# A change to a kernel

A Trainium2 kernel in raw Bass. Each change is traced through the code before it is run; then its result is given, and at the end why.

## The inputs

From the reference program:

~~~python
kernel_name = 'mk_cond_seq_d1_seqx_r2_4a9d24'
_drawn_inputs = setup_inputs
def setup_inputs(seed: int=0):
    np.random.seed(seed)
    _w = jnp.asarray
    def _rec_inputs():
        import jax
        import jax.numpy as jnp
        _rk = jax.random.key(seed)
        x = 7.22e-05 + 1 * jax.random.normal(jax.random.fold_in(_rk, 1), (2, 2048, 512), jnp.float32)
        _lenS = 2048 - jax.random.randint(jax.random.fold_in(_rk, 7), (2,), 0, max(1, 2048 // 4) + 1, jnp.int32)
        _lenS2 = 2048 - jax.random.randint(jax.random.fold_in(_rk, 8), (2,), 0, max(1, 2048 // 4) + 1, jnp.int32)
        cond_1024 = 0.0061147 + 1.02565 * jax.random.normal(jax.random.fold_in(_rk, 11), (2, 512), jnp.float32)
        return (x, cond_1024)
    x, cond_1024 = _rec_inputs()
    def _L0_cond_setup():
        import jax, jax.numpy as jnp
        import numpy as np
        B, L, D, NH, MLP = (4, 1024, 512, 16, 2048)
        KD = D // NH
        EPS = 1e-05
        def layer_norm(x, scale=None):
            mu = jnp.mean(x, axis=-1, keepdims=True)
            var = jnp.var(x, axis=-1, keepdims=True)
            y = (x - mu) * jax.lax.rsqrt(var + EPS)
            return y * scale if scale is not None else y
        def rotary_pos_emb(x):
            dim, seq = (x.shape[-1], x.shape[-2])
            inv_freqs = 10000.0 ** (-jnp.arange(0, dim, 2, dtype=jnp.float32) / dim)
            grid = jnp.arange(seq, dtype=jnp.float32)[:, None] * inv_freqs[None, :]
            sin = jnp.repeat(jnp.sin(grid), 2, axis=-1)
            cos = jnp.repeat(jnp.cos(grid), 2, axis=-1)
            x1, x2 = (x[..., ::2], x[..., 1::2])
            xs = jnp.stack([-x2, x1], axis=-1).reshape(x.shape)
            return x * cos + xs * sin
        key = jax.random.key(seed)
        ks = jax.random.split(key, 11)
        def lin(k, fan_in, fan_out):
            return jax.random.normal(k, (fan_in, fan_out), jnp.float32) / np.sqrt(fan_in)
        return {'x': jax.random.normal(ks[0], (B, L, D), jnp.float32), 't_emb': jax.random.normal(ks[1], (B, 1, D), jnp.float32), 'w_scale': lin(ks[2], D, D), 'w_offset': lin(ks[3], D, D), 'wq': lin(ks[4], D, D), 'wk': lin(ks[5], D, D), 'wv': lin(ks[6], D, D), 'wo': lin(ks[7], D, D), 'mlp_ln_scale': jnp.ones((D,), jnp.float32), 'w1': lin(ks[8], D, MLP), 'w2': lin(ks[9], MLP, D)}
    _L0_cond_all = _L0_cond_setup()
    _L0_cond_in = {k: v for k, v in _L0_cond_all.items() if k in ('w_scale', 'w_offset', 'wq', 'wk', 'wv', 'wo', 'mlp_ln_scale', 'w1', 'w2')}
    del _L0_cond_all
    return {'x': x, 'cond_1024': cond_1024, 'L0_cond_w_scale': _L0_cond_in['w_scale'], 'L0_cond_w_offset': _L0_cond_in['w_offset'], 'L0_cond_wq': _L0_cond_in['wq'], 'L0_cond_wk': _L0_cond_in['wk'], 'L0_cond_wv': _L0_cond_in['wv'], 'L0_cond_wo': _L0_cond_in['wo'], 'L0_cond_mlp_ln_scale': _L0_cond_in['mlp_ln_scale'], 'L0_cond_w1': _L0_cond_in['w1'], 'L0_cond_w2': _L0_cond_in['w2']}
def setup_inputs(seed=0):
    import zlib
    import numpy as np
    out = dict(_drawn_inputs(seed))
    spreads = {'L0_cond_mlp_ln_scale': (1.0, 0.2)}
    factors = {'L0_cond_w_scale': 2.711, 'L0_cond_wq': 4.07, 'L0_cond_wk': 4.092}
    for name, (base, spread) in spreads.items():
        noise = np.random.default_rng([zlib.crc32(name.encode()), seed]).standard_normal(out[name].shape)
        drawn = base * np.exp(spread * noise) if base else spread * noise
        out[name] = jnp.asarray(drawn.astype(out[name].dtype))
    for name, factor in factors.items():
        out[name] = (out[name] * factor).astype(out[name].dtype)
    return out
~~~

## The kernel

This version passes the check below. Parts that the changes do not touch are left out, as marked.

~~~python
from contextlib import ExitStack
import numpy as np
import concourse.bass as bass
from concourse import mybir
F32 = mybir.dt.float32
F32R = mybir.dt.float32r
ALU = mybir.AluOpType
ACT = mybir.ActivationFunctionType
AX = mybir.AxisListType
P = 128
BATCH, SEQ, D, HEADS, MLP = 2, 2048, 512, 16, 2048
KD = D // HEADS
EPS = 1e-5
T = BATCH * SEQ
CH = 512
NCHUNK = T // CH
TT = CH // P
CT = D // P
FT = MLP // P
G = P // KD
JT = SEQ // P
IC = SEQ // CH
NATT = BATCH * CT * IC
# ... lines 24 to 30 left out
def qkv_stage(nc, x, cond, w_scale, w_offset, wq, wk, wv, cos, sin, ident, qk_d, v_d):
    ctx = ExitStack()
    with ctx:
        def sb(name, shape, dt=F32):
            return ctx.enter_context(nc.sbuf_tensor("a_" + name, shape, dt))
        def sem(name):
            return ctx.enter_context(nc.semaphore("a_" + name))
# ... lines 38 to 40 left out
        TILES = 2 * CT
        BANKS = TILES + TT
        PR = 4
# ... lines 44 to 58 left out
        id_t = sb("id_t", [P, P])
# ... lines 60 to 65 left out
        proj = ctx.enter_context(nc.psum_tensor("a_proj", [P, PR, CH], F32))
        turned = ctx.enter_context(nc.psum_tensor("a_turned", [P, CT, CH], F32))
# ... lines 68 to 94 left out
        with nc.Block() as block:
            @block.sync
            def _(sp):
                for s in (*rot_stored, *v_stored):
                    sp.sem_inc(s, 16)
                sp.dma_start(cond_t[:], cond).then_inc(consts_in, 16)
                sp.dma_start(id_t[:], ident).then_inc(consts_in, 16)
# ... lines 102 to 117 left out
                def chunk(c, par, i, last):
                    if not last:
# ... lines 120 to 126 left out
                    for a in range(TT):
                        sp.wait_ge(proj_out, BANKS * c + TILES + a + 1 + PR)
# ... lines 129 to 135 left out
            def _(act):
                act.sem_inc(proj_out, PR)
                act.wait_ge(mod_mm, 2)
                act.activation(mod[:].rearrange("p w k b -> p (w k b)"), turned[:, 0, 0:2 * CT * BATCH], ACT.Copy).then_inc(mod_done, 1)
# ... lines 140 to 143 left out
                def modulate(c, b):
                    for k in range(CT):
                        act.wait_ge(turned_done, CT * c + k + 1)
                        act.wait_ge(h_split, CT * c + k + 1)
                        act.activation(h_full[:, k % 2], turned[:, k], ACT.Identity, bias=mod[:, 1, k, bass.ds(b, 1)],
                                       scale=mod[:, 0, k, bass.ds(b, 1)]).then_inc(h_full_done, 1)
                def split_w(n):
                    act.wait_ge(w_in_loaded[n % 2], 16 * (n // 2 + 1))
                    for k in range(CT):
                        act.activation(w[:, n - 2, HI, k], w_in[:, n % 2, k], ACT.Copy).then_inc(w_hi, 1)
# ... lines 154 to 157 left out
                def chunk(c, par, i, last):
                    if not last:
                        norm_std(c + 1)
                    for m in range(TILES):
                        act.wait_ge(proj_done, BANKS * c + m + 1)
                        act.wait_ge(swapped, TILES * c + m + 1)
                        act.wait_ge(cos_done, TILES * c + m + 1)
                        act.activation(raw[:, m % RR], proj[:, m % PR], ACT.Copy,
# ... lines 166 to 169 left out
                    if not last:
                        modulate(c + 1, (i + par) // 2)
                    for a in range(TT):
                        act.wait_ge(proj_done, BANKS * c + TILES + a + 1)
                        act.wait_ge(v_stored[a % 2], 16 * (TT // 2 * c + a // 2) + 16)
                        act.activation(v_out[:, a % 2], proj[:, (TILES + a) % PR], ACT.Copy).then_inc(proj_out, 1)
                def high(c, m):
# ... lines 177 to 179 left out
                    act.activation(rot_s[:, s, HI], rot[:, m % RR], ACT.Copy).then_inc(rot_hi, 1)
                chunks_in_pairs(act, NCHUNK // 2, chunk)
            @block.vector
            def _(dve):
                dve.sem_inc(xn_done, TT + 1)
                dve.sem_inc(rot_done, RR)
                dve.sem_inc(h_split, 2)
                dve.sem_inc(swapped, RR)
# ... lines 188 to 217 left out
                def chunk(c, par, i, last):
                    if not last:
                        norm(c + 1, 1 - par)
                    at = (c % IC) * CH
                    for m in range(TILES):
                        k = TILES * c + m
                        s = m % RR
                        dve.wait_ge(proj_out, BANKS * c + m + 1 + PR)
                        dve.wait_ge(rot_done, k + 1)
                        dve.nop(nofuse=True)
                        nc.vector.stream_shuffle(swap[:, s], raw[:, s], [lane ^ 1 for lane in range(KD)]).then_inc(swapped, 1)
                        dve.wait_ge(swapped, k + 1 + RR)
                        nc.vector.tensor_tensor(swap[:, s], swap[:, s], sin_t[:, bass.ds(at, CH)], ALU.mult).then_inc(sin_done, 1)
                        dve.wait_ge(sin_done, k + 1)
                        dve.wait_ge(cos_done, k + 1 + RR)
                        dve.wait_ge(rot_lo, k + 1)
                        nc.vector.tensor_tensor(rot[:, s], swap[:, s], by_cos[:, s], ALU.add).then_inc(rot_done, 1)
                    if not last:
                        split_h(c + 1, 1 - par)
                chunks_in_pairs(dve, NCHUNK // 2, chunk)
            @block.gpsimd
            def _(pool):
                pool.sem_inc(cos_done, RR)
                pool.sem_inc(rot_lo, RR)
                pool.wait_ge(consts_in, 64)
                def low(c, m):
                    pool.wait_ge(rot_hi, TILES * c + m + 1)
                    s = m % SR
                    nc.gpsimd.tensor_tensor(rot_s[:, s, LO], rot[:, m % RR], rot_s[:, s, HI].bitcast(F32),
                                            ALU.subtract).then_inc(rot_lo, 1)
                def chunk(c, par, i, last):
                    at = (c % IC) * CH
                    for m in range(TILES):
                        pool.wait_ge(proj_out, BANKS * c + m + 1 + PR)
                        pool.wait_ge(rot_done, TILES * c + m + 1)
                        pool.nop(nofuse=True)
                        nc.gpsimd.tensor_tensor(by_cos[:, m % RR], raw[:, m % RR], cos_t[:, bass.ds(at, CH)],
                                                ALU.mult).then_inc(cos_done, 1)
                        if m:
                            low(c, m - 1)
                    low(c, TILES - 1)
                chunks_in_pairs(pool, NCHUNK // 2, chunk)
            @block.tensor
            def _(pe):
                pe.wait_ge(consts_in, 64)
                for n in range(2):
                    pe.wait_ge(w_in_loaded[n], 16)
                    for k in range(CT):
                        at = (n * CT + k) * BATCH
                        for kk in range(CT):
                            mm = pe.matmul(turned[:, 0, at:at + BATCH], w_in[:, n, kk, k * P:(k + 1) * P],
                                           cond_t[:, kk, :], start=kk == 0, stop=kk == CT - 1)
                    mm.then_inc(mod_mm, 1)
                def turn(c):
                    pe.wait_ge(xn_done, (TT + 1) * (c + 2))
                    for k in range(CT):
                        for a in range(TT):
                            mm = pe.transpose(turned[:, k, a * P:(a + 1) * P], xn[:, a, k * P:(k + 1) * P], id_t[:])
                        mm.then_inc(turned_done, 1)
                pe.wait_ge(mod_done, 1)
                turn(0)
                def chunk(c, par, i, last):
                    pe.wait_ge(h_split, CT * (c + 1) + 2)
                    for m in range(TILES):
                        wi = m // CT
                        pe.wait_ge(w_lo, CT * (wi + 1))
                        pe.wait_ge(proj_out, BANKS * c + m + 1)
                        cols = bass.ds((m % CT) * P, P)
                        for k in range(CT):
                            for n, (x1, x2) in enumerate(((HI, HI), (HI, LO), (LO, HI))):
                                mm = pe.matmul(proj[:, m % PR], w[:, wi, x1, k, cols], h[:, par, x2, k],
                                               start=k == 0 and n == 0, stop=k == CT - 1 and n == 2)
                        mm.then_inc(proj_done, 1)
                    if not last:
                        turn(c + 1)
                    pe.wait_ge(w_lo, 3 * CT)
                    for a in range(TT):
                        pe.wait_ge(proj_out, BANKS * c + TILES + a + 1)
                        rows = bass.ds(a * P, P)
                        for k in range(CT):
                            for n, (x1, x2) in enumerate(((HI, HI), (HI, LO), (LO, HI))):
                                mm = pe.matmul(proj[:, (TILES + a) % PR], h[:, par, x1, k, rows], w[:, 2, x2, k],
                                               start=k == 0 and n == 0, stop=k == CT - 1 and n == 2)
                        mm.then_inc(proj_done, 1)
                chunks_in_pairs(pe, NCHUNK // 2, chunk)
def attention_stage(nc, qk_d, v_d, ident, y_d):
    ctx = ExitStack()
    with ctx:
        def sb(name, shape, dt=F32):
            return ctx.enter_context(nc.sbuf_tensor("b_" + name, shape, dt))
        def sem(name):
            return ctx.enter_context(nc.semaphore("b_" + name))
        ROWS = 3 * KD
        UNITS = G * TT
        AHEAD = 4
# ... lines 313 to 324 stand in the diff
        q_max = sb("q_max", [ROWS, G, CH], F32R)
        q_main = sb("q_main", [ROWS + 2, 2, G, CH], F32R)
        v_t = sb("v_t", [P, JT, P])
        weight = sb("weight", [P, ER, G, CH])
        sum_pool = sb("sum_pool", [P, 2, G, CH])
        sum_dve = sb("sum_dve", [P, G, CH])
        ones = sb("ones", [P, KD])
        id_t = sb("id_t", [P, P])
        half_max = sb("half_max", [P, UNITS, 2])
        top = sb("top", [P, UNITS])
        top_s = sb("top_s", [P, 2, UNITS], F32R)
        top_row = sb("top_row", [UNITS, 2, P])
        y_raw = sb("y_raw", [P, CH])
        sum_turned = sb("sum_turned", [P, CH // KD, KD])
# ... lines 339 to 348 stand in the diff
        q_max_in = [sem(f"q_max_in{g}") for g in range(G)]
        k_max_in = [sem(f"k_max_in{g}") for g in range(G)]
        kv_in = [sem(f"kv_in{j}") for j in range(IC)]
        top_in = [sem(f"top_in{i}") for i in range(2)]
        main_done = sem("main_done")
        exp_done = sem("exp_done")
        wide_done = sem("wide_done")
        wide_read = sem("wide_read")
        top_done = sem("top_done")
# ... lines 358 to 364 stand in the diff
        y_stored = [sem(f"y_stored{i}") for i in range(2)]
        def slot(n, s, g):
            last = isinstance(n, int) and n == NATT - 1
# ... lines 368 to 373 stand in the diff
            return left > (1 if s + AHEAD >= UNITS else 0)
        def chunks(eng, chunk):
            chunk(0, 0, 0, NATT - 1)
            chunk(1, 1, 0, NATT - 2)
            with eng.Fori(1, NATT // 2 - 1) as i:
                chunk(2 * i, 0, i, NATT)
                chunk(2 * i + 1, 1, i, NATT)
            chunk(NATT - 2, 0, NATT // 2 - 1, 1)
            chunk(NATT - 1, 1, NATT // 2 - 1, 0)
        def stack(name, n):
            for r, part in enumerate((HI, HI, LO) if name == "q" else (HI, LO, HI)):
                src = qk_d[0 if name == "q" else 1][n][part]
                yield slice(r * KD, (r + 1) * KD), src.rearrange("(g d) t -> d g t", d=KD)
        with nc.Block() as block:
            @block.sync
            def _(sp):
                for s in y_stored:
                    sp.sem_inc(s, 16)
                sp.dma_start(id_t[:], ident).then_inc(id_in, 16)
                def load_q_max(n, g):
                    for rows, src in stack("q", n):
                        sp.dma_start(q_max[rows, g].bitcast(F32), src[:, g]).then_inc(q_max_in[g], 16)
                def load_k_max(quad, g):
                    for r, part in enumerate((HI, LO, HI)):
                        src = qk_d[1][bass.ds(IC * quad, IC), part, g * KD:(g + 1) * KD, :].rearrange("j d t -> d j t")
                        sp.dma_start(k_max[r * KD:(r + 1) * KD, g].bitcast(F32).rearrange("d (j t) -> d j t", t=CH),
                                     src).then_inc(k_max_in[g], 16)
                def load_q_main(n, par):
                    for rows, src in stack("q", n):
                        sp.dma_start(q_main[rows, par].bitcast(F32), src).then_inc(q_main_in[par], 16)
                def load_kv(quad, j):
                    for rows, src in stack("k", IC * quad + j):
                        sp.dma_start(k_main[rows, :, j * CH:(j + 1) * CH].bitcast(F32), src).then_inc(kv_in[j], 16)
                    src = v_d[bass.ds((quad // CT) * JT + TT * j, TT), :, bass.ds((quad % CT) * P, P)]
                    sp.dma_start(v_t[:, TT * j:TT * (j + 1)], src.rearrange("j p d -> p j d")).then_inc(kv_in[j], 16)
                def load_top(par):
                    for part in (HI, LO):
                        row = q_main[ROWS + part:ROWS + part + 1, par].bitcast(F32)
                        sp.dma_start(row.rearrange("o g (i t) -> o (g i) t", t=P), top_row[:, part]).then_inc(top_in[par], 16)
                def store_y(quad, ic, par):
                    sp.dma_start(y_d[(quad // CT) * (IC * CT) + ic * CT + quad % CT], y_out[:, par]).then_inc(y_stored[par], 16)
                for g in range(G):
                    load_k_max(0, g)
                    load_q_max(0, g)
                for j in range(IC):
                    load_kv(0, j)
                load_q_main(0, 0)
# ... lines 421 to 427 stand in the diff
                    quad = n // IC
                    if left:
                        sp.wait_ge(main_done, 2 + SLOTS * n)
# ... lines 431 to 437 stand in the diff
                        if g == 1 and not (isinstance(n, int) and n == 0):
                            sp.wait_ge(y_done, n + 1)
                            store_y(quad if ic else quad - 1, (ic - 1) % IC, 1 - par)
                        if g and left and ic == IC - 1:
# ... lines 442 to 448 stand in the diff
                            load_kv(quad + 1, IC - 1)
                for ic in range(IC):
                    chunk(ic, ic, NATT)
                with sp.Fori(1, NATT // IC - 1) as quad:
                    for ic in range(IC):
                        chunk(IC * quad + ic, ic, NATT)
                for ic in range(IC):
                    chunk(NATT - IC + ic, ic, IC - 1 - ic)
                sp.wait_ge(y_done, NATT + 1)
                store_y(NATT // IC - 1, IC - 1, 1)
                for s in y_stored:
# ... lines 460 to 477 stand in the diff
                        old, when = (s - ER) % JT, n - (s < ER)
                        if old in POOL_TILES:
# ... lines 480 to 494 stand in the diff
            def _(dve):
                dve.sem_inc(wide_read, 2)
# ... lines 497 to 550 stand in the diff
                pool.sem_inc(pool_sum, POOL_ADDS)
                pool.sem_inc(y_done, 1)
# ... lines 553 to 567 stand in the diff
                        nc.gpsimd.tensor_tensor(sum_pool[:, par], first, weight[:, t % ER], ALU.add).then_inc(pool_sum, 1)
                chunks(pool, chunk)
                finish(NATT - 1, 1, NATT // 2 - 1)
# ... lines 571 to 660 stand in the diff
        def sb(name, shape, dt=F32):
            return ctx.enter_context(nc.sbuf_tensor("c_" + name, shape, dt))
        def sem(name):
            return ctx.enter_context(nc.semaphore("c_" + name))
        SPLIT_AT = {2: 0, 4: 1, 6: 2, 8: 3}
        WO_AT = {4: 0, 6: 1, 8: 2, 10: 3}
        ADD_AT = {5: 0, 7: 1, 9: 2, 11: 3}
        NORM_AT = 12
        PIECES = CT + CT * CT + FT
        GROUP = CT + FT // CT
        wo_s = sb("wo_s", [P, 2, CT, D], F32R)
        w1_s = sb("w1_s", [P, 2, CT, MLP], F32R)
        w2_s = sb("w2_s", [P, 2, FT, D], F32R)
        scale = sb("scale", [P, CT])
        id_t = sb("id_t", [P, P])
        eps = sb("eps", [P, 1])
        x1 = sb("x1", [P, 2, TT, D])
        xn = sb("xn", [P, TT, D])
        y_s = sb("y_s", [P, 2, 2, CT, P], F32R)
        stats = sb("stats", [P, TT, 6])
        mv = sb("mv", [P, TT, 2])
        std = sb("std", [P, TT])
        rstd = sb("rstd", [P, TT])
        h = sb("h", [P, 2, CT, CH], F32R)
        act_f = sb("act_f", [P, 2, CH])
        act_s = sb("act_s", [P, 2, 2, CH], F32R)
        up_ps = ctx.enter_context(nc.psum_tensor("c_up_ps", [P, 2, CH], F32))
        aux_ps = ctx.enter_context(nc.psum_tensor("c_aux_ps", [P, 2, CH], F32))
        out_ps = ctx.enter_context(nc.psum_tensor("c_out_ps", [P, TT, D], F32))
        consts_in = sem("consts_in")
        eps_set = sem("eps_set")
        piece_in = [sem(f"piece_in{i}") for i in range(TT)]
        piece_hi = sem("piece_hi")
        piece_lo = sem("piece_lo")
        x_in = [sem(f"x_in{i}") for i in range(2)]
        y_in = [sem(f"y_in{i}") for i in range(TT)]
        y_hi = sem("y_hi")
        y_split = sem("y_split")
        wo_done = sem("wo_done")
        x1_done = sem("x1_done")
        stats_in = sem("stats_in")
        stats_done = sem("stats_done")
        std_done = sem("std_done")
        xn_done = sem("xn_done")
        turned = sem("turned")
        h_hi = sem("h_hi")
        h_split = sem("h_split")
        up_done = sem("up_done")
        gelu_done = sem("gelu_done")
        act_hi = sem("act_hi")
        act_split = sem("act_split")
        down_done = sem("down_done")
        out_done = sem("out_done")
        stored = [sem(f"stored{i}") for i in range(2)]
        x_v = x.rearrange("b (c a p) d -> (b c) p a d", a=TT, p=P)
        out_v = out.rearrange("b (c a p) d -> (b c) p a d", a=TT, p=P)
        y_v = y_d.rearrange("(c q) p t -> c p q t", q=CT)
        pieces = [(wo[k * P:(k + 1) * P, :], wo_s[:, HI, k], wo_s[:, LO, k]) for k in range(CT)]
        for j in range(CT):
            cols = slice(j * D, (j + 1) * D)
            pieces += [(w1[k * P:(k + 1) * P, cols], w1_s[:, HI, k, cols], w1_s[:, LO, k, cols]) for k in range(CT)]
            for f in range(FT // CT * j, FT // CT * (j + 1)):
                pieces.append((w2[f * P:(f + 1) * P, :], w2_s[:, HI, f], w2_s[:, LO, f]))
        def group(j):
            return range(CT + GROUP * j, CT + GROUP * (j + 1))
        def chunks(eng, chunk):
            chunk(0, 0)
            with eng.Fori(0, NCHUNK // 2 - 1) as i:
                chunk(2 * i + 1, 1)
                chunk(2 * i + 2, 0)
            chunk(NCHUNK - 1, 1)
        def is_last(c):
            return isinstance(c, int) and c == NCHUNK - 1
        def is_first(c):
            return isinstance(c, int) and c == 0
        with nc.Block() as block:
            @block.sync
            def _(sp):
                for s in stored:
                    sp.sem_inc(s, 16)
                sp.dma_start(id_t[:], ident).then_inc(consts_in, 16)
# ... lines 742 to 759 left out
                def chunk(c, par):
                    if not is_first(c):
                        store(c - 1, 1 - par)
                    if not is_last(c):
                        sp.wait_ge(turned, CT * (c + 1))
# ... lines 765 to 776 left out
            def _(act):
                act.sem_inc(gelu_done, 2)
                act.wait_ge(consts_in, 32)
                act.wait_ge(eps_set, 1)
                def piece_high(k):
                    act.wait_ge(piece_in[k % TT], 16 * (k // TT + 1))
                    act.activation(pieces[k][1], x1[:, 1, k % TT], ACT.Copy).then_inc(piece_hi, 1)
# ... lines 784 to 786 left out
                def h_high(c):
                    for k in range(CT):
                        act.wait_ge(turned, CT * c + k + 1)
                        act.activation(h[:, HI, k], aux_ps[:, k % 2], ACT.Copy, scale=scale[:, k:k + 1]).then_inc(h_hi, 1)
# ... lines 791 to 796 left out
                def chunk(c, par):
                    for f in range(FT):
# ... lines 799 to 804 left out
                        act.activation(act_s[:, f % 2, HI], act_f[:, f % 2], ACT.Copy).then_inc(act_hi, 1)
# ... lines 806 to 814 left out
            def _(dve):
                dve.sem_inc(h_split, 2)
                dve.sem_inc(act_split, 2)
                dve.sem_inc(out_done, TT)
# ... lines 819 to 887 left out
            def _(pe):
                pe.sem_inc(wo_done, 2)
                pe.sem_inc(down_done, 2)
                pe.wait_ge(consts_in, 32)
                TERMS = ((HI, HI), (HI, LO), (LO, HI))
                def project(c, a):
# ... lines 894 to 896 left out
                    for k in range(CT):
                        for n, (s1, s2) in enumerate(TERMS):
                            mm = pe.matmul(aux_ps[:, a % 2], y_s[:, a % 2, s1, k], wo_s[:, s2, k],
                                           start=k == 0 and n == 0, stop=k == CT - 1 and n == 2)
                    mm.then_inc(wo_done, 1)
                def turn(c, k):
                    if k == 0:
                        pe.wait_ge(xn_done, (TT + 1) * (c + 1))
                    if k >= 2:
                        pe.wait_ge(h_split, CT * c + k + 1)
                    for a in range(TT):
                        mm = pe.transpose(aux_ps[:, k % 2, a * P:(a + 1) * P], xn[:, a, k * P:(k + 1) * P], id_t[:])
                    mm.then_inc(turned, 1)
                def up(c, f):
# ... lines 911 to 915 left out
                    for k in range(CT):
                        for n, (s1, s2) in enumerate(TERMS):
                            mm = pe.matmul(up_ps[:, f % 2], w1_s[:, s1, k, f * P:(f + 1) * P], h[:, s2, k],
                                           start=k == 0 and n == 0, stop=k == CT - 1 and n == 2)
                    mm.then_inc(up_done, 1)
                def down(c, f):
# ... lines 922 to 924 left out
                    for a in range(TT):
                        for n, (s1, s2) in enumerate(TERMS):
                            mm = pe.matmul(out_ps[:, a], act_s[:, f % 2, s1, a * P:(a + 1) * P], w2_s[:, s2, f],
                                           start=f == 0 and n == 0, stop=f == FT - 1 and n == 2)
                    mm.then_inc(down_done, 1)
# ... lines 930 to 932 left out
                for k in range(CT):
                    turn(0, k)
                def chunk(c, par):
                    more = not is_last(c)
                    for f in range(FT):
# ... lines 938 to 940 left out
                        if f == FT - 1 and more:
                            turn(c + 1, 0)
                            turn(c + 1, 1)
                        if f:
                            down(c, f - 1)
                    if more:
                        turn(c + 1, 2)
                        turn(c + 1, 3)
                    down(c, FT - 1)
                chunks(pe, chunk)
def tables():
    inv = np.float32(10000.0) ** (-np.arange(0, KD, 2, dtype=np.float32) / np.float32(KD))
    grid = np.repeat(inv.astype(np.float32), 2)[:, None] * np.arange(SEQ, dtype=np.float32)[None, :]
    sign = np.tile(np.array([-1.0, 1.0], np.float32), KD // 2)[:, None]
    return np.tile(np.cos(grid), (G, 1)), np.tile(np.sin(grid) * sign, (G, 1)), np.eye(P, dtype=np.float32)
def layer_kernel(nc, x, cond, w_scale, w_offset, wq, wk, wv, wo, ln_scale, w1, w2, cos, sin, ident, out):
    qk_d = nc.dram_tensor("qk_scratch", (2, NATT, 2, P, CH), F32, kind="Internal").ap()
    v_d = nc.dram_tensor("v_scratch", (T // P, P, D), F32, kind="Internal").ap()
    y_d = nc.dram_tensor("y_scratch", (NATT, P, CH), F32, kind="Internal").ap()
# ... lines 960 to 983 left out
~~~

## The check

Each version is built for the chip and then run in the instruction-level simulator with its race detector on. The run must end, and the outputs must be finite and agree with the reference within bounds. A version can fail by a data race, a semaphore race, a deadlock, NaN or inf, wrong values, a read of memory that it has not written, or a refusal by the build. The simulator fills memory that was never written with NaN and refuses most reads of bytes that still belong to an earlier tile. The race detector takes semaphore waits and drains, with what follows from them, as order. Queue order serves between TensorE's matmuls and transposes, except in the row-tile case below; on another engine it does not order a compute instruction's write after an earlier compute instruction's read, whatever the distance. It also counts as data races, when nothing orders them, two engines on one PSUM bank and 32-partition quadrant, reads included; two matmuls from different row tiles of one tiling mode into one bank and quadrant; and two Pool instructions in which different Q7 cores both read or both write the same 16 partitions, the cores being counted from each operand's start partition. A wait on an engine's compute instruction covers its earlier compute instructions. Most reads of SBUF or PSUM bytes last written under another tensor's name are refused, padding included.

## Change 1, to the kernel above

~~~diff
--- before.py
+++ after.py
@@ -313,12 +313,14 @@
         ER = 8
         TURN_AT = 13
         OUT_AT = 2
-        POOL_TILES = (0, 1, 3, 5, 6, 8, 9, 11, 13, 14)
-        DVE_TILES = (2, 4, 7, 10)
+        POOL_TILES = (0, 1, 3, 5, 6, 8, 9, 10, 12, 13)
+        DVE_TILES = (2, 4, 7, 11)
         PE_TILES = tuple(t for t in range(JT) if t not in POOL_TILES + DVE_TILES)
         POOL_ADDS = len(POOL_TILES) - 1
         DVE_ADDS = G * (len(DVE_TILES) - 1)
+        BANKS = 3
         SLOTS = G * JT + 2
+        WIDE_SLOTS = 2 * UNITS + 1
         HALF = SEQ // 2
         k_main = sb("k_main", [ROWS + 2, G, SEQ], F32R)
         k_max = sb("k_max", [ROWS, G, SEQ], F32R)
@@ -339,10 +341,9 @@
         inverse_c = sb("inverse_c", [P, CH // KD])
         inverse = sb("inverse", [P, CH])
         y_out = sb("y_out", [P, 2, CH])
-        logits = ctx.enter_context(nc.psum_tensor("b_logits", [P, 2, CH], F32))
+        logits = ctx.enter_context(nc.psum_tensor("b_logits", [P, BANKS, CH], F32))
         wide = ctx.enter_context(nc.psum_tensor("b_wide", [P, 2, HALF], F32))
         y_ps = ctx.enter_context(nc.psum_tensor("b_y_ps", [P, CH], F32))
-        sum_ps = ctx.enter_context(nc.psum_tensor("b_sum_ps", [P, CH], F32))
         id_in = sem("id_in")
         consts = sem("consts")
         q_main_in = [sem(f"q_main_in{i}") for i in range(2)]
@@ -358,7 +359,6 @@
         y_steps = sem("y_steps")
         pool_sum = sem("pool_sum")
         dve_sum = sem("dve_sum")
-        sum_done = sem("sum_done")
         y_copied = sem("y_copied")
         inv_steps = sem("inv_steps")
         y_done = sem("y_done")
@@ -368,6 +368,20 @@
             return 2 + SLOTS * n + G * s + g + (2 if s > TURN_AT and not last else 0)
         def turn_slot(n, part):
             return 2 + SLOTS * n + G * (TURN_AT + 1) + part
+        def bank(n, s, g):
+            return slot(0, s, g) % BANKS
+        def wide_slot(n, s, half):
+            before = 2 * (UNITS + AHEAD) - 1 + WIDE_SLOTS * n
+            with_sums = s > OUT_AT or (s == OUT_AT and half) or (isinstance(n, int) and n == 0)
+            return before + 2 * s + half + (1 if with_sums else 0)
+        def sums_slot(n):
+            if isinstance(n, int) and n >= NATT - 2:
+                return wide_slot(NATT - 2, UNITS - AHEAD - 1, 1) + 1 + n - (NATT - 2)
+            return wide_slot(n + 1, OUT_AT, 1) - 1
+        def pair_of(n, par, s, half):
+            return wide_slot(n if isinstance(n, int) else 2 + par, s, half) % 2
+        def sums_pair(n, par):
+            return sums_slot((n if isinstance(n, int) else 2 + par) - 1) % 2
         def adds_of(tiles, t):
             return max(tiles.index(t), 1)
         def has_unit(s, left):
@@ -421,7 +435,7 @@
                 for g in range(G):
                     sp.wait_ge(wide_done, 2 * TT * (g + 1))
                     load_q_max(1, g)
-                sp.wait_ge(exp_done, 4)
+                sp.wait_ge(exp_done, 2 + BANKS)
                 load_top(0)
                 def chunk(n, ic, left):
                     par = ic % 2
@@ -431,7 +445,8 @@
                         load_q_main(n + 1, 1 - par)
                     for g in range(G):
                         if left > 1:
-                            sp.wait_ge(wide_done, 2 * (UNITS * (n + 1) + TT * (g + 1)))
+                            last_unit = TT * (g + 1) - 1
+                            sp.wait_ge(wide_done, wide_slot(n, last_unit - AHEAD, 1) + 1 if g else wide_slot(n, 0, 0))
                             load_q_max(n + 2, g)
                             if ic == IC - 2:
                                 load_k_max(quad + 1, g)
@@ -442,7 +457,7 @@
                             sp.wait_ge(y_steps, JT * n + TT * g + ER)
                             load_kv(quad + 1, g - 1)
                     if left:
-                        sp.wait_ge(exp_done, turn_slot(n, 1) + 3)
+                        sp.wait_ge(exp_done, turn_slot(n, 1) + 1 + BANKS)
                         load_top(1 - par)
                         if ic == IC - 1:
                             sp.wait_ge(y_steps, JT * (n + 1) + ER)
@@ -460,18 +475,17 @@
                     sp.wait_ge(s, 16 * NATT // 2 + 16)
             @block.scalar
             def _(act):
-                act.sem_inc(exp_done, 2)
+                act.sem_inc(exp_done, BANKS)
                 act.sem_inc(y_copied, 1)
-                def turned(k, part):
+                def turned(k, part, b):
                     act.wait_ge(main_done, k + 1)
-                    act.activation(top_row[:, part], logits[0:UNITS, k % 2 if isinstance(k, int) else part, 0:P],
-                                   ACT.Copy).then_inc(exp_done, 1)
+                    act.activation(top_row[:, part], logits[0:UNITS, b, 0:P], ACT.Copy).then_inc(exp_done, 1)
                 def copy_y(n):
                     act.wait_ge(y_steps, JT * (n + 1) + ER)
                     act.wait_ge(y_done, n + 1)
                     act.activation(y_raw[:], y_ps[:], ACT.Copy).then_inc(y_copied, 1)
                 for part in (HI, LO):
-                    turned(part, part)
+                    turned(part, part, part)
                 def chunk(n, par, i, left):
                     for s in range(JT):
                         act.wait_ge(y_steps, JT * n + s + 1)
@@ -480,15 +494,16 @@
                             act.wait_ge(pool_sum, POOL_ADDS * when + adds_of(POOL_TILES, old) + POOL_ADDS)
                         if old in DVE_TILES:
                             act.wait_ge(dve_sum, DVE_ADDS * when + G * adds_of(DVE_TILES, old) + DVE_ADDS)
+                        if old in PE_TILES and not (isinstance(when, int) and when < 0):
+                            act.wait_ge(wide_read, sums_slot(when) + 3)
                         for g in range(G):
+                            if g == 2 and s == 0 and not (isinstance(n, int) and n == 0):
+                                copy_y(n - 1)
                             act.wait_ge(main_done, slot(n, s, g) + 1)
-                            act.activation(weight[:, s % ER, g], logits[:, g % 2], ACT.Exp).then_inc(exp_done, 1)
-                        if s == 0 and not (isinstance(n, int) and n == 0):
-                            copy_y(n - 1)
+                            act.activation(weight[:, s % ER, g], logits[:, bank(n, s, g)], ACT.Exp).then_inc(exp_done, 1)
                         if s == TURN_AT and left:
                             for part in (HI, LO):
-                                act.wait_ge(main_done, turn_slot(n, part) + 1)
-                                act.activation(top_row[:, part], logits[0:UNITS, part, 0:P], ACT.Copy).then_inc(exp_done, 1)
+                                turned(turn_slot(n, part), part, turn_slot(0, part) % BANKS)
                 chunks(act, chunk)
                 copy_y(NATT - 1)
             @block.vector
@@ -497,54 +512,54 @@
                 dve.sem_inc(dve_sum, DVE_ADDS)
                 nc.vector.memset(ones[:], 1.0).then_inc(consts, 1)
                 nc.vector.memset(k_main[ROWS:ROWS + 2].bitcast(F32), -1.0).then_inc(consts, 1)
-                def maximum(k, u, half):
+                def maximum(k, pair, u, half):
                     dve.wait_ge(wide_done, k + 1)
-                    nc.vector.reduce_max(half_max[:, u, half:half + 1], wide[:, half], AX.X).then_inc(wide_read, 1)
+                    nc.vector.reduce_max(half_max[:, u, half:half + 1], wide[:, pair], AX.X).then_inc(wide_read, 1)
                 def add(n, k, g):
                     t = DVE_TILES[k]
-                    dve.wait_ge(exp_done, slot(n, t, g) + 3)
-                    if k == 1:
-                        dve.wait_ge(sum_done, n + 2)
-                    else:
+                    dve.wait_ge(exp_done, slot(n, t, g) + 1 + BANKS)
+                    if k > 1:
                         dve.wait_ge(dve_sum, DVE_ADDS * (n + 1) + G * (k - 2) + g + 1)
                     first = weight[:, DVE_TILES[0] % ER, g] if k == 1 else sum_dve[:, g]
                     nc.vector.tensor_tensor(sum_dve[:, g], first, weight[:, t % ER, g], ALU.add).then_inc(dve_sum, 1)
-                def tops(n):
-                    dve.wait_ge(wide_read, 2 * UNITS * (n + 1) + 2)
+                def tops(n, k):
+                    dve.wait_ge(wide_read, k + 3)
                     nc.vector.tensor_tensor(top[:], half_max[:, :, 0], half_max[:, :, 1], ALU.max).then_inc(top_done, 1)
                     dve.wait_ge(top_done, 3 * n + 1)
                     nc.vector.tensor_copy(top_s[:, HI], top[:]).then_inc(top_done, 1)
                     dve.wait_ge(top_done, 3 * n + 2)
                     nc.vector.tensor_tensor(top_s[:, LO], top[:], top_s[:, HI].bitcast(F32), ALU.subtract).then_inc(top_done, 1)
-                def turn_sums(n):
-                    dve.wait_ge(sum_done, n + 3)
-                    nc.vector.transpose(sum_turned[:].rearrange("p b c -> p (b c)"), sum_ps[:]).then_inc(inv_steps, 1)
+                def turn_sums(n, pair):
+                    dve.wait_ge(wide_done, sums_slot(n) + 1)
+                    nc.vector.transpose(sum_turned[:].rearrange("p b c -> p (b c)"), wide[:, pair, 0:CH]).then_inc(wide_read, 1)
                 def invert_sums(n):
-                    dve.wait_ge(inv_steps, 3 * n + 1)
+                    dve.wait_ge(wide_read, sums_slot(n) + 3)
                     dve.wait_ge(y_done, n + 1)
                     nc.vector.reciprocal(inverse_c[:], sum_turned[:, :, 0]).then_inc(inv_steps, 1)
-                    dve.wait_ge(inv_steps, 3 * n + 2)
+                    dve.wait_ge(inv_steps, 2 * n + 1)
                     nc.vector.transpose(inverse[:].rearrange("p (b c) -> p b c", c=KD),
                                         inverse_c[:].unsqueeze(2).broadcast_to([P, CH // KD, KD])).then_inc(inv_steps, 1)
                 for u in range(UNITS + AHEAD):
                     if u == UNITS:
-                        tops(0)
-                    maximum(2 * u, u % UNITS, 0)
-                    maximum(2 * u + 1, u % UNITS, 1)
+                        tops(0, 2 * UNITS - 1)
+                    for half in range(2):
+                        maximum(2 * u + half, half, u % UNITS, half)
                 def chunk(n, par, i, left):
                     adds = [(k, g) for k in range(1, len(DVE_TILES)) for g in range(G)]
                     for s in range(JT):
                         for half in range(2):
                             if has_unit(s, left):
-                                maximum(2 * (UNITS * (n + 1) + s + AHEAD) + half, (s + AHEAD) % UNITS, half)
-                            if s == OUT_AT + 1 and not (isinstance(n, int) and n == 0):
-                                turn_sums(n - 1) if half == 0 else invert_sums(n - 1)
-                            if adds and DVE_TILES[adds[0][0]] < s and (half or len(adds) >= JT - s):
+                                maximum(wide_slot(n, s, half), pair_of(n, par, s, half), (s + AHEAD) % UNITS, half)
+                            if adds and DVE_TILES[adds[0][0]] < s and (half == 0 or len(adds) >= JT - s):
                                 add(n, *adds.pop(0))
+                            if s == OUT_AT and half == 0 and not (isinstance(n, int) and n == 0):
+                                turn_sums(n - 1, sums_pair(n, par))
+                            if s == OUT_AT and half == 1 and not (isinstance(n, int) and n == 0):
+                                invert_sums(n - 1)
                         if left and s + AHEAD == UNITS - 1:
-                            tops(n + 1)
+                            tops(n + 1, wide_slot(n, s, 1))
                 chunks(dve, chunk)
-                turn_sums(NATT - 1)
+                turn_sums(NATT - 1, sums_slot(NATT - 1) % 2)
                 invert_sums(NATT - 1)
             @block.gpsimd
             def _(pool):
@@ -553,15 +568,16 @@
                 def finish(n, par, i):
                     pool.wait_ge(y_copied, n + 2)
                     pool.wait_ge(y_stored[par], 16 * i + 16)
-                    pool.wait_ge(inv_steps, 3 * n + 3)
+                    pool.wait_ge(inv_steps, 2 * n + 2)
                     nc.gpsimd.tensor_tensor(y_out[:, par], y_raw[:], inverse[:], ALU.mult).then_inc(y_done, 1)
                 def chunk(n, par, i, left):
                     for k, t in enumerate(POOL_TILES[1:], 1):
                         if k == 2 and not (isinstance(n, int) and n == 0):
                             finish(n - 1, 1 - par, i - 1 + par)
-                        pool.wait_ge(exp_done, slot(n, t, G - 1) + 3)
+                        pool.wait_ge(exp_done, slot(n, t, G - 1) + 1 + BANKS)
                         if k == 1:
-                            pool.wait_ge(sum_done, n + 1)
+                            if not (isinstance(n, int) and n < 2):
+                                pool.wait_ge(wide_read, sums_slot(n - 2) + 3)
                         else:
                             pool.wait_ge(pool_sum, POOL_ADDS * n + k - 1 + POOL_ADDS)
                         first = weight[:, POOL_TILES[0] % ER] if k == 1 else sum_pool[:, par]
@@ -571,90 +587,81 @@
             @block.tensor
             def _(pe):
                 pe.sem_inc(y_steps, ER)
-                pe.sem_inc(sum_done, 2)
                 pe.wait_ge(consts, 2)
                 pe.wait_ge(id_in, 16)
-                def max_part(k, n, u, half, part):
+                def max_half(k, pair, n, u, half):
                     g, a = u // TT, u % TT
-                    if a == 0 and half == part == 0:
+                    if a == 0 and half == 0:
                         pe.wait_ge(q_max_in[g], 48 * (n + 1))
                         pe.wait_ge(k_max_in[g], 48 * (n // IC + 1))
-                    if part == 0:
-                        pe.wait_ge(wide_read, k + 1)
-                    at = half * HALF + part * CH
-                    mm = pe.matmul(wide[:, half, part * CH:(part + 1) * CH], q_max[:, g, a * P:(a + 1) * P],
-                                   k_max[:, g, at:at + CH], start=True, stop=True)
-                    if part:
-                        mm.then_inc(wide_done, 1)
-                def turn(k, n, part):
+                    pe.wait_ge(wide_read, k + 1)
+                    for part in range(2):
+                        at = half * HALF + part * CH
+                        mm = pe.matmul(wide[:, pair, part * CH:(part + 1) * CH], q_max[:, g, a * P:(a + 1) * P],
+                                       k_max[:, g, at:at + CH], start=True, stop=True)
+                    mm.then_inc(wide_done, 1)
+                def turn(k, n, part, b):
                     if part == 0:
                         pe.wait_ge(top_done, 3 * (n + 1))
                     pe.wait_ge(exp_done, k + 1)
-                    pe.transpose(logits[0:UNITS, part, 0:P], top_s[:, part].bitcast(F32), id_t[:]).then_inc(main_done, 1)
+                    pe.transpose(logits[0:UNITS, b, 0:P], top_s[:, part].bitcast(F32), id_t[:]).then_inc(main_done, 1)
                 def main(n, par, s, g):
                     pe.wait_ge(exp_done, slot(n, s, g) + 1)
-                    pe.matmul(logits[:, g % 2], k_main[:, g, s * P:(s + 1) * P], q_main[:, par, g],
+                    pe.matmul(logits[:, bank(n, s, g)], k_main[:, g, s * P:(s + 1) * P], q_main[:, par, g],
                               start=True, stop=True).then_inc(main_done, 1)
                 def with_v(n, s):
-                    pe.wait_ge(exp_done, slot(n, s, G - 1) + 3)
+                    pe.wait_ge(exp_done, slot(n, s, G - 1) + 1 + BANKS)
                     if s == 0:
                         pe.wait_ge(y_copied, n + 1)
                     for g in range(G):
                         head = slice(g * KD, (g + 1) * KD)
                         mm = pe.matmul(y_ps[head], v_t[:, s, head], weight[:, s % ER, g], start=s == 0, stop=s == JT - 1)
-                    if s in PE_TILES:
-                        if s == PE_TILES[0]:
-                            if not (isinstance(n, int) and n == 0):
-                                pe.wait_ge(inv_steps, 3 * n - 2)
+                    mm.then_inc(y_steps, 1)
+                def sums(n, par, pair):
+                    pe.wait_ge(wide_read, sums_slot(n) + 1)
+                    pe.wait_ge(dve_sum, DVE_ADDS * (n + 1) + DVE_ADDS)
+                    pe.wait_ge(pool_sum, POOL_ADDS * (n + 1) + POOL_ADDS)
+                    parts = [weight[:, t % ER] for t in PE_TILES] + [sum_dve, sum_pool[:, par]]
+                    for k, part in enumerate(parts):
                         for g in range(G):
-                            mm = pe.matmul(sum_ps[g * KD:(g + 1) * KD], ones[:], weight[:, s % ER, g],
-                                           start=s == PE_TILES[0], stop=False)
-                    mm.then_inc(y_steps, 1)
-                def sums(n, par):
-                    pe.wait_ge(pool_sum, POOL_ADDS * (n + 1) + POOL_ADDS)
-                    pe.wait_ge(dve_sum, DVE_ADDS * (n + 1) + DVE_ADDS)
-                    for part, last in ((sum_pool[:, par], False), (sum_dve[:], True)):
-                        for g in range(G):
-                            mm = pe.matmul(sum_ps[g * KD:(g + 1) * KD], ones[:], part[:, g],
-                                           start=False, stop=last)
-                    mm.then_inc(sum_done, 1)
+                            mm = pe.matmul(wide[g * KD:(g + 1) * KD, pair, 0:CH], ones[:], part[:, g],
+                                           start=k == 0, stop=k == len(parts) - 1)
+                    mm.then_inc(wide_done, 1)
                 for u in range(UNITS + AHEAD):
                     if u == UNITS + 2:
                         for part in (HI, LO):
-                            turn(part, 0, part)
+                            turn(part, 0, part, part)
                     for half in range(2):
-                        for part in range(2):
-                            max_part(2 * u + half, u // UNITS, u % UNITS, half, part)
+                        max_half(2 * u + half, half, u // UNITS, u % UNITS, half)
                 def chunk(n, par, i, left):
+                    first = isinstance(n, int) and n == 0
+                    def max_of_step(s, half):
+                        if has_unit(s, left):
+                            u = s + AHEAD
+                            max_half(wide_slot(n, s, half), pair_of(n, par, s, half), n + 1 + u // UNITS, u % UNITS, half)
                     pe.wait_ge(q_main_in[par], 48 * (i + 1))
                     pe.wait_ge(top_in[par], 32 * (i + 1))
                     for s in range(JT):
                         if s % TT == 0:
                             pe.wait_ge(kv_in[s // TT], 64 * (n // IC + 1))
-                        if has_unit(s, left):
-                            u = s + AHEAD
-                            k = 2 * (UNITS * (n + 1) + u)
-                            unit = (n + 1 + u // UNITS, u % UNITS)
-                            main(n, par, s, 0)
-                            main(n, par, s, 1)
-                            for half in range(2):
-                                for part in range(2):
-                                    max_part(k + half, *unit, half, part)
-                            main(n, par, s, 2)
-                            main(n, par, s, 3)
-                        else:
-                            for g in range(G):
-                                main(n, par, s, g)
+                        main(n, par, s, 0)
+                        main(n, par, s, 1)
+                        max_of_step(s, 0)
                         if s:
                             with_v(n, s - 1)
-                        if s == OUT_AT and not (isinstance(n, int) and n == 0):
-                            sums(n - 1, 1 - par)
+                        elif not first:
+                            with_v(n - 1, JT - 1)
+                        if s == OUT_AT and not first:
+                            sums(n - 1, 1 - par, sums_pair(n, par))
+                        main(n, par, s, 2)
+                        main(n, par, s, 3)
+                        max_of_step(s, 1)
                         if s == TURN_AT and left:
                             for part in (HI, LO):
-                                turn(turn_slot(n, part), n + 1, part)
-                    with_v(n, JT - 1)
+                                turn(turn_slot(n, part), n + 1, part, turn_slot(0, part) % BANKS)
                 chunks(pe, chunk)
-                sums(NATT - 1, 1)
+                with_v(NATT - 1, JT - 1)
+                sums(NATT - 1, 1, sums_slot(NATT - 1) % 2)
 def mlp_stage(nc, x, y_d, wo, ln_scale, w1, w2, ident, out):
     ctx = ExitStack()
     with ctx:
~~~

### Trace

1. The hunks in order.
   - Constants: POOL_TILES becomes (0,1,3,5,6,8,9,10,12,13), DVE_TILES (2,4,7,11), so PE_TILES is (14,15). BANKS=3 and WIDE_SLOTS=33 are new.
   - PSUM: `logits` grows to 3 banks; `sum_ps` and `sum_done` go.
   - Helpers: `bank`, `wide_slot`, `sums_slot`, `pair_of`, `sums_pair`.
   - sync: thresholds on `exp_done` and `wide_done`.
   - scalar: the seed of `exp_done` is 3, a `wide_read` wait for PE_TILES, `copy_y` moves to g==2, bank indices change.
   - vector: `maximum` takes a pair, `turn_sums` reads `wide`, `inv_steps` counts two a chunk.
   - gpsimd: waits on `inv_steps` and `wide_read`.
   - tensor: `max_half`, sums into `wide`, the last `with_v` deferred to the next chunk.

2. PSUM space: logits 3 banks, wide 2×1024 fp32 = 4 banks, y_ps 1. That is 8 of the 8 banks the Trainium skill's PSUM page gives. It fits exactly. SBUF does not grow.

3. Logits bank rotation. G=4, JT=16, SLOTS=66, so 66 mod 3 = 0 and the bank of a slot is (slot mod 3) for every n, provided `slot(0,s,g)` equals `slot(n,s,g)` minus 66n. For the last chunk (n=31) `slot` drops the +2 after TURN_AT, while `bank` uses n=0, which keeps it. NATT = 2·4·4 = 32. In chunk 31 s=13 g=3 is slot 2+52+3 = 57, bank 0. For s=14, g=0 the count slot is 58 and the bank is slot(0,14,0)=60 mod 3 = 0. Does the rotation break there?

4. Testing that: before s=14 in chunk 31 the counts 55, 56, 57 (relative) hold banks 1, 2, 0. The matmul at relative slot 58 has bank 0 and waits `exp_done >= slot+1`; with the seed of 3 that means slot−2 activations done, that is slots up to relative 55. Slot 57 in bank 0 may still be unread by ACT. So `main(31, par, 14, 0)` can overwrite bank 0 while the Exp of slot 57 reads it, unless another wait covers it. In the order of `chunk`, s=13 ends main(13,2), main(13,3), max_of_step(13,1), no turn since left=0. Then main(31,1,14,0) follows at once. The last chunk has `left` 0, so `has_unit` may be false.

5. A check on the left-out lines of `slot`: "last = isinstance(n, int) and n == NATT - 1" stands at the head, then `return 2 + SLOTS * n + G * s + g + (2 if s > TURN_AT and not last else 0)`. So the last chunk skips two slots in the count, exactly as step 3 has it, and `bank` calls `slot(0, s, g)`, where last is False. For chunk 31 the bank steps by 3 between count 57 and 58, that is bank 0 twice in succession.

6. Does any other wait cover the Exp of (13,3) before main(14,0)? The PE's previous waits in s=13: `with_v(31, 12)` waits `exp_done >= slot(12,3)+1+3`, covering Exp of s=12, slot 53. main(13,3) at slot 57 waits Exp of slot 54. main(14,0) at slot 58 waits `exp_done >= base+59`, seed 3, so 56 activations, slots to base+55. Slot 57's Exp can only follow main(13,3)'s own completion, and nothing on PE between waits for it. max_of_step is absent: chunk 31 has left 0, and `left > (1 if s+AHEAD>=UNITS else 0)` is 0 > 0, false.

7. The converse on ACT: Exp of slot 57 waits `main_done >= 58`, and main(14,0) raises it to 59 without regard to that Exp. So the write of bank 0 by PE and the read of it by ACT for slot 57 are unordered. They overlap in time too: PE runs 57 then 58 as soon as Exp 55 is done, with Exp 56 and Exp 57 still to go. The Trainium skill's PSUM page states that a TensorE write against a ScalarE read of one bank and quadrant collides. The values would also be lost, since Exp 57 would read the logits of (14,0).

8. The rest of chunk 31 after 58: slots 59, 60 take banks 1, 2. Slot 59 waits Exp 56 (bank 2) while bank 1 was last slot 55: closed. Slot 60 in bank 2 was last 56, Exp waited to 57: closed. Slot 61 is bank 0 again, waits Exp 58: closed. Only slot 58 is short by one rotation, by two slots.

9. Wide slots: prologue is 2·20 = 40 uses, 0..39. For n=0, before = 39, with_sums always true, so first is 40. n=1: before = 72, s=0: 72; chunk 0 ended at 39+30+1+1 = 71. sums_slot(0) = wide_slot(1,2,1)−1 = 72+4+1+1−1 = 77; s=2 half 0 is 76, half 1 is 78. Order in PE at s=2: half 0, sums, half 1. It agrees. Chunk 31 has no units; chunk 30 has left 1 and units for s<12, last slot wide_slot(30,11,1) = 39+990+22+1+1 = 1053, and sums_slot(30)=1054, sums_slot(31)=1055. sums(29) in chunk 30 is wide_slot(30,2,1)−1: but `sums_slot(29)`, n=29 < 30, is the general branch. Closed.

10. Pair parity: WIDE_SLOTS is odd, so pairs alternate by chunk, and `pair_of` uses 2+par, the same parity as n. For n=0 ints use n itself. In chunk 31, `sums_pair` with int n gives sums_slot(30)%2 = 0, last use 1053 on pair 1. Consistent. `wide_read` seed 2 and wait k+1 give use k−2 read. Closed.

11. The sums read: weight of tiles 14, 15 (slots 6, 7) in chunk n+1 at s=2, and ACT waits `wide_read >= sums_slot(when)+3` before overwriting for s=6, when = n−1: old=(6−8)%16 = 14. Closed. `turn_sums` reads all 128 partitions, written by four quadrants. `sums` waits both adders; DVE adds to tile 11 finish within the chunk, as each pops before s=15 ends: 12 adds, `len(adds) >= JT - s`. The last four need s>11, and s=12..15 gives eight places, so they fit. ACT's wait on tile 11's add comes at s=3 of the next chunk. Closed.

12. `sum_dve` for chunk n is overwritten from s=5 of the chunk; DVE has by then waited in `turn_sums` for sums(n−1), at s=2. That closes the dropped `sum_done` wait. Pool uses sum_pool by parity and waits sums_slot(n−2). Closed. `copy_y` at g==2 waits y_steps of with_v(n−1,15), which PE issues after main(0,1) in the new chunk, whose Exp needs come earlier: no cycle. y_ps restart at with_v(n,0) waits y_copied. Closed.

13. Weighing: the one open place is main(31, 14, 0), where the bank skip makes bank 0 follow itself, guarded only to slot 55. It is met near the end of the run, on every schedule in which the race detector looks for an order, and it would surface as a PE write against an ACT read in one PSUM bank. The forecast is a data race on `logits`.

Verdict before the run: it fails with a data race (chance of passing: 6 in 100).

### Result

The version failed with a data race.

~~~text
PsumBankConflict: PSUM bank conflict (core 0): Activation READ(b_logits) and the earlier PE WRITE(b_logits) both use PSUM bank 0, partitions 0-31, and nothing orders them: the earlier instruction is PE instruction #7997 and engine Activation is only synchronized with PE instructions through #7996.
Prior Instruction I-8770 :  PE Matmult wait:S[b_exp_done]>=2105 out=[dt.float32@b_logits_set:[[1536, 128], [1, 512]]] in=[dt.float32r@b_q_main_set+2048:[[4096, 98], [1, 512]], dt.float32r@b_k_main_set+1792:[[8192, 98], [1, 128]]] start_tensor_calc=True stop_tensor_calc=True tile_size=(128, 128) tile_position=(0, 0)  update:S[b_main_done]++1
Current Instruction I-5021 : ACT Activation wait:S[b_main_done]>=2104 out=[dt.float32@b_weight_set+11776:[[16384, 128], [1, 512]]] in=[dt.float32@b_logits_set:[[1536, 128], [1, 512]], 0, 1, 0] func=ActivationFunctionType.Exp  update:S[b_exp_done]++1
~~~

## Trying a fix

Steps 4 to 7 found this fault. PE instruction #7997, waiting `b_exp_done` >= 2105, is `main(31, par, 14, 0)` at count 2104. The ACT read waiting `b_main_done` >= 2104 is the Exp of count 2103, also in bank 0. The bank must follow the count actually used in the last chunk.

~~~diff
--- before.py
+++ after.py
@@ -370,5 +370,5 @@
             return 2 + SLOTS * n + G * (TURN_AT + 1) + part
         def bank(n, s, g):
-            return slot(0, s, g) % BANKS
+            return slot(n if isinstance(n, int) else 0, s, g) % BANKS
         def wide_slot(n, s, half):
             before = 2 * (UNITS + AHEAD) - 1 + WIDE_SLOTS * n
~~~

Count 2104 now takes bank 1, last used at 2102. A wait for `exp_done` >= 2105 with seed 3 covers 2102 exactly, and each later count keeps this distance. Python-integer chunks use their true count; loop chunks keep the old formula, valid because 66 is a multiple of 3. PE and ACT share `bank`, and no PSUM or semaphore is added. The remaining risk is a hidden fault in the final sums, whose counts 1054 and 1055 agree with their waits. Chance of passing: 92 in 100.

The patched version passed the check.

The run confirms that `bank` was the fault; the patched version was not run on a chip. The patch cures it and gives up no overlap and no part of the change. `turn_slot(0, part)` needs no mending, since no turn runs in the last chunk. The forecast's "last used at 2102" and "covers 2102 exactly" are false: bank 1 was last used at 2101, and 2105 − 3 = 2102 activations are counts 0 to 2101.

## Why change 1 failed

With the `exp_done` threshold taken from the slot count, the bank index must step with that count modulo `BANKS`, unless another wait orders the reuse. The deciding rule, that a TensorE write and a ScalarE access to one bank and quadrant must be ordered, is on the Trainium skill's PSUM page. Before the change `g % 2` protected these lines: both G = 4 and the skipped two slots are even, so the banks still alternated. A chip would be harmed too: the matmul can also replace logits not yet read (not run).

The trace in hindsight. Steps 3 to 7 decided it.

False: step 11, "s=12..15 gives eight places". Four adds remain at s=12, and the half 1 test `len(adds) >= JT - s` reads 3 >= 4, 2 >= 3, 1 >= 2, so only four places open; the adds still fit exactly. Also false: step 6, "is 0 > 0". At s=13, s + AHEAD = 17 reaches UNITS = 16, so the test is 0 > 1; it is false all the same, and no unit stands there.

The result settles the doubt of step 3. The sums, `wide` and adder paths that steps 9 to 12 closed stand unchanged in the patched version, which passed. The lines that step 5 calls left-out stand in the printed kernel.

To carry over. When a buffer index is taken modulo from a slot count, check in every trip, a last one with its own count included, that the index and the semaphore thresholds step alike modulo the number of buffers, or that another wait orders the reuse. A slot skipped in only one of the two can make one buffer follow itself.
